# A change to a kernel

A Trainium2 kernel in raw Bass. Each change is traced through the code before it is run; then its result is given, and at the end why.

## The inputs

From the reference program:

~~~python
kernel_name = 'mk_sandwich_d1_jaxref_r8_21e0ab'
~~~

The reference program's inputs, by name, type and shape:

~~~text
L0_attn_x: float32 [4, 1024, 128]
L0_attn_Wq: float32 [128, 128]
L0_attn_bq: float32 [128]
L0_attn_Wk: float32 [128, 128]
L0_attn_bk: float32 [128]
L0_attn_Wv: float32 [128, 128]
L0_attn_bv: float32 [128]
L0_attn_Wo: float32 [128, 128]
L0_attn_bo: float32 [128]
L0_ffn_Wq: float32 [128, 128]
L0_ffn_bq: float32 [128]
L0_ffn_Wk: float32 [128, 128]
L0_ffn_bk: float32 [128]
L0_ffn_Wv: float32 [128, 128]
L0_ffn_bv: float32 [128]
L0_ffn_Wo: float32 [128, 128]
L0_ffn_bo: float32 [128]
L0_ffn_ln1_g: float32 [128]
L0_ffn_ln1_b: float32 [128]
L0_ffn_ln2_g: float32 [128]
L0_ffn_ln2_b: float32 [128]
L0_ffn_gate_w: float32 [128, 8]
L0_ffn_gate_b: float32 [8]
L0_ffn_W1: float32 [8, 128, 512]
L0_ffn_b1: float32 [8, 512]
L0_ffn_W2: float32 [8, 512, 128]
L0_ffn_b2: float32 [8, 128]
~~~

## The kernel

This version passes the check below. Parts that the changes do not touch are left out, as marked.

~~~python
from contextlib import ExitStack
import concourse.bass as bass
from concourse import mybir
F32 = mybir.dt.float32
F32R = mybir.dt.float32r
BF16 = mybir.dt.bfloat16
ALU = mybir.AluOpType
ACT = mybir.ActivationFunctionType
AX = mybir.AxisListType
P = 128
D = 128
B, T = 4, 1024
TB = T // P
NT = B * TB
H, DH = 16, 8
GH = 4
G = H // GH
S = B * G
HW = P // GH
SCALE = DH ** -0.5
EPS = 1e-5
E, FF = 8, 512
FT = FF // P
HALF = 512
HQ = HALF // P
BIG = -1.0e30
ROW_MAX = 3 * DH + 2
# ... lines 28 to 32 left out
PROBS = 4
# ... lines 34 to 39 left out
PART_ROWS = 3 * DH
REST_ROWS = 4
FIXED_ROWS = REST_ROWS * H + REST_ROWS + 2
EARLY_GROUPS = 2
# ... lines 44 to 81 left out
SECOND = dict(JOIN, x1=8, **{k: 9 + v for k, v in GROUP.items()})
ENTER_BLOCK = dict(JOIN, gain=8, w=9, turn=11, turned=11, high=12, low=13, logits=15, gate=15)
# ... lines 84 to 89 stand in the diff
              "dve": ("recip", "y", "stats1", "stats2", "turned", "values", "q_out", "k_out", "gate", "soft", "probs", "pick0",
                      "pick1", "pos"),
# ... lines 92 to 96 left out
FIRST_GROUPS = 4
def row_steps():
    out = {}
    def put(slot, at, table, stage, n):
        for name, k in table.items():
            step = at + k
            s = slot
            while step >= plan_of(s).nq:
                step -= plan_of(s).nq
                s += 1
            out.setdefault((s, step), []).append((name, s, (stage, n)))
# ... lines 108 to 113 left out
    for b in range(B - 1):
        put(S + 4 * b + 4, 0, BATCH, "batch", B + b)
# ... lines 116 to 121 stand in the diff
            put(S + k, 10, {"beta": 0}, "beta", k // 2)
    return out
def program():
    rows = row_steps()
# ... lines 126 to 170 left out
        rows = slice(HW * j, HW * j + PART_ROWS)
# ... lines 172 to 174 left out
def put_group(sp, put, query, key, n, split):
    b, h = n // 2, n % 2
    tokens = slice(h * HALF, (h + 1) * HALF)
    for c in range(3):
        rows = slice(c * DH, (c + 1) * DH)
        sp.dma_start(query[b, :, rows, tokens], split["q", QUERY_PARTS[c]][:, :].bitcast(F32)).then_inc(put, 16)
        sp.dma_start(key[b, :, rows, tokens], split["k", KEY_PARTS[c]][:, :].bitcast(F32)).then_inc(put, 16)
def three(pe, out, a, b, start=True, stop=True):
    pe.matmul(out, a[0], b[0], start=start, stop=False)
    pe.matmul(out, a[0], b[1], start=False, stop=False)
# ... lines 185 to 191 stand in the diff
            return ctx.enter_context(nc.sbuf_tensor(f"at_{name}", shape, dt))
        def sem(name):
            return ctx.enter_context(nc.semaphore(f"at_{name}"))
        def bank(name):
            return ctx.enter_context(nc.psum_tensor(f"at_{name}", [P, HALF], F32))
        probs = [sb(f"probs{i}", [P, GH, HALF]) for i in range(PROBS)]
# ... lines 198 to 202 left out
        osb = sb("osb", [P, 2, HALF])
        a_bank = [bank(f"a{i}") for i in range(A_BANKS)]
# ... lines 205 to 211 stand in the diff
        rstd = [sb(f"rstd{k}", [P, HQ]) for k in (1, 2)]
# ... lines 213 to 216 left out
        logits, exped = sb("logits", [P, TB, E]), sb("exped", [P, TB, E])
# ... lines 218 to 222 left out
        o_read, o_put = sem("o_read"), [sem(f"o_put{i}") for i in range(2)]
# ... lines 224 to 227 left out
        den_landed, inverse_put, heads_landed = sem("den_landed"), sem("inverse_put"), sem("heads_landed")
        put, scattered, gw_made = sem("put"), sem("scattered"), sem("gw_made")
# ... lines 230 to 239 left out
        place = {step: k for k, step in enumerate(ring)}
        row_order = [(what,) + n for what, s, n in steps if what in ENGINE_OF]
        row_number = {}
        for who in row_done:
# ... lines 244 to 249 left out
        def done(eng, semaphore, kind, s, n, per=1):
            if (s, n) in number.get(kind, {}):
                eng.wait_ge(semaphore, per * number[kind][s, n])
        def after(eng, name, key):
            r = (name,) + key
            if r in row_number:
                eng.wait_ge(row_done[ENGINE_OF[name]], row_number[r])
# ... lines 257 to 266 left out
        def bank_of(step):
            return a_bank[place[step] % A_BANKS]
        def block_of(x, n):
            return x[:, n * HQ:(n + 1) * HQ, :]
        def pair_of(b):
            return slice(b * TB, (b + 1) * TB)
# ... lines 273 to 403 left out
        def _(dve):
            counted = [0]
            R = routing
            def then(op):
                counted[0] += 1
                op.then_inc(dve_inner, 1)
                dve.wait_ge(dve_inner, counted[0])
# ... lines 411 to 417 left out
            def rows_step(step):
                what, s, n = step
                stage, k = n
                r = (what,) + n
                if what == "recip":
                    c = count_before("recip", r)
# ... lines 424 to 430 stand in the diff
                    last_use(dve, "w", r)
                    return dve.tensor_tensor(y[:, :, :], tiles(bank_of(("project", s, n))),
                                             row(bo[1 if stage == "enter" else 0]), ALU.add)
# ... lines 434 to 445 left out
                    return dve.tensor_copy(t32[:, :], bank_of(("turn", s, n))[:, :])
# ... lines 447 to 471 left out
                    then(dve.tensor_reduce(R["top"][:, :], logits[:, :, :], AX.X, ALU.max))
                    return dve.tensor_tensor(logits[:, :, :], logits[:, :, :], R["top"][:, :, None].broadcast_to(wide),
                                             ALU.subtract)
                if what == "probs":
                    after(dve, "exp", n)
                    then(dve.tensor_reduce(R["total"][:, :], exped[:, :, :], AX.X, ALU.add))
                    then(dve.reciprocal(R["total"][:, :], R["total"][:, :]))
                    return dve.tensor_tensor(R["probs"][:, :, :], exped[:, :, :],
                                             R["total"][:, :, None].broadcast_to(wide), ALU.mult)
                if what in ("pick0", "pick1"):
                    c = int(what[-1])
                    after(dve, ("probs", "pick0")[c], n)
# ... lines 484 to 493 stand in the diff
                    qt, kh, heads, w = plan_of(s).chunks[n]
# ... lines 495 to 525 left out
        def _(pool):
            counted = [0]
            def then(op):
                counted[0] += 1
                op.then_inc(pool_inner, 1)
                pool.wait_ge(pool_inner, counted[0])
# ... lines 532 to 556 left out
            def rows_step(step):
# ... lines 558 to 593 left out
                if what == "beta":
                    need("norm2b", ("second", k))
                    last = [q for q in (("turn", "second", k),) if q in row_number]
                    pool.wait_ge(row_done["pe"], row_number[last[0]])
                    passed()
                    return binary(block_of(kept_u, k), block_of(kept_u, k), row(rows["ln1_b"]), ALU.add)
# ... lines 600 to 606 stand in the diff
                    free("logits", r)
# ... lines 608 to 661 left out
        def _(sp):
            def rows_step(step):
                what, s, n = step
                stage, k = n
# ... lines 666 to 678 stand in the diff
                    half = slice(h * HALF, (h + 1) * HALF)
                    sp.wait_ge(inverse_put, 16 * (l * B + b + 1))
                    last_use(sp, "heads_t", r)
                    sp.dma_start(num_in[:, :], by_head[l][b, :, 0:DH, half]).then_inc(heads_landed, 16)
                    sp.dma_start(inv_in[:, :],
                                 inverses[l][b, :, None, half].broadcast_to([H, DH, HALF])).then_inc(heads_landed, 16)
# ... lines 685 to 714 left out
            for step in steps:
# ... lines 716 to 735 left out
                elif what == "oev":
                    l, b, g = place_of(s)
                    done(sp, o_read, "oev", s, n)
                    if s >= 1:
                        sp.wait_ge(o_put[n], 16 * s)
                    sp.dma_start(sums[l][b, g, :, n * HALF:(n + 1) * HALF], osb[:, n, :]).then_inc(o_put[n], 16)
                elif ENGINE_OF.get(what) == "sp":
                    rows_step(step)
# ... lines 744 to 776 stand in the diff
    "pe": {"turn": 1.38, "values": 2.43, "k": 2.82, "q": 2.84},
# ... lines 778 to 783 left out
        def sb(name, shape, dt=F32):
            return ctx.enter_context(nc.sbuf_tensor(f"first_{name}", shape, dt))
        def sem(name):
            return ctx.enter_context(nc.semaphore(f"first_{name}"))
# ... lines 788 to 795 left out
        put = sem("put")
        turned32 = [sb(f"turned32_{i}", [P, HALF]) for i in range(2)]
        normed = [sb(f"normed{i}", [P, HQ, D]) for i in range(4)]
        stats = [sb(f"stats{i}", [P, HQ, 6]) for i in range(2)]
        mean_var = [sb(f"mean_var{i}", [P, HQ, 2]) for i in range(2)]
        root = [sb(f"root{i}", [P, HQ]) for i in range(2)]
        scale = [sb(f"scale{i}", [P, HQ]) for i in range(2)]
        shift = [sb(f"shift{i}", [P, HQ]) for i in range(2)]
# ... lines 804 to 809 left out
        def after(eng, who, step, n):
            if n >= 0:
                eng.wait_ge(made[who, step], n + 1)
# ... lines 813 to 940 left out
TILE = HALF
REGION = NT * P + TILE
TILES = 2 * NT * P // TILE + E - 1
SPARE = E * REGION
XS_ROWS = SPARE + (E - 1) * TILE
TABLE = {"region": 0, "full": E, "lower": 2 * E, "tile": 2 * E + E * E, "tile_row": 2 * E + E * E + TILES}
TABLE_COLS = 2 * E + E * E + 2 * TILES
# ... lines 948 to 958 stand in the diff
    "dve": {"mix": .61, "stats1": .76, "scale1": .98, "gain": 1.42, "add_w": 1.83, "stats2": 2.19, "scale2": 2.59,
# ... lines 960 to 966 stand in the diff
    "dve": ("lo0", "lo1", "rows_out-2", "x_lo+1", "lo2", "lo3"),
# ... lines 968 to 974 stand in the diff
        for step in TILE_STEPS.get(who, ()):
            name, shift = (step[:-2], int(step[-2:])) if step[-2] in "+-" else (step, 0)
# ... lines 977 to 984 stand in the diff
        def sem(name):
            return ctx.enter_context(nc.semaphore(f"t_{name}"))
        def bank(name):
            return ctx.enter_context(nc.psum_tensor(f"t_bank_{name}", [P, HALF], F32))
        def two(name, shape, dt=F32):
            return [sb(f"{name}{i}", shape, dt) for i in range(2)]
        def two_sems(name):
# ... lines 992 to 1002 stand in the diff
        chosen, spread, pos_f, weight = R["chosen"], R["spread"], R["pos_f"], R["weight"]
        top, total, probs, seen, pos = R["top"], R["total"], R["probs"], R["seen"], R["pos"]
        moved, before_all = sb("moved", [P, E]), sb("before_all", [P, 2, NT])
        out_pos = sb("out_pos", [P, 2, NT], mybir.dt.uint32)
        count, filled = sb("count", [P, E]), sb("filled", [P, E])
# ... lines 1008 to 1012 left out
        route = sb("route", [P, 2 * TILES + E], mybir.dt.int32)
# ... lines 1014 to 1026 left out
        l_mv = [two(f"l_mv{k}", [P, HQ, 2]) for k in (1, 2)]
        l_root = [two(f"l_root{k}", [P, HQ]) for k in (1, 2)]
        l_scale = [two(f"l_scale{k}", [P, HQ]) for k in (1, 2)]
        l_shift = [two(f"l_shift{k}", [P, HQ]) for k in (1, 2)]
        h_bank = [bank(f"h{i}") for i in range(FT)]
        y_bank, x_bank, o_bank, g_bank = bank("y"), bank("x"), bank("o"), bank("g")
# ... lines 1033 to 1050 stand in the diff
        out_placed = sem("out_placed")
        def after(eng, stage, who, step, n):
            if (stage, step, n) in number[who]:
                eng.wait_ge(done[who], number[who][stage, step, n])
        def chain(eng, who, op):
            counted[who] += 1
            op.then_inc(inner[who], 1)
            eng.wait_ge(inner[who], counted[who])
        def tiles(x):
            return x[:, :].rearrange("p (t c) -> p t c", t=HQ)
        def row(x):
# ... lines 1062 to 1090 stand in the diff
                             x_rows[:, 0:HQ, :]).then_inc(fill_put, 16)
# ... lines 1092 to 1097 stand in the diff
                sp.dma_start(ys[t * TILE:(t + 1) * TILE, :].rearrange("(t p) d -> p t d", p=P),
                             y_tok[t % 2][:, :, :]).then_inc(y_stored[t % 2], 16)
# ... lines 1100 to 1128 left out
        def _(pe):
# ... lines 1130 to 1132 left out
            for stage, step, n in order["pe"]:
# ... lines 1134 to 1140 left out
                elif step == "turn":
                    after(pe, "enter", "dve", "w", n)
                    after(pe, "enter", "dve", "w_lo", n - 2)
                    for t in range(HQ):
                        mm = pe.transpose(turn_bank[i][:, t * P:(t + 1) * P], kept_u[:, n * HQ + t, :], ident[:, :])
# ... lines 1146 to 1168 stand in the diff
                    for t in range(HQ):
                        mm = pe.transpose(x_bank[:, t * P:(t + 1) * P], x_tok[i][:, t, :], ident[:, :])
# ... lines 1171 to 1185 left out
                elif step == "back":
                    after(pe, "tile", "act", "y_out", n)
                    after(pe, "tile", "dve", "rows_out", n - 1)
                    for t in range(HQ):
                        mm = pe.transpose(o_bank[:, t * P:(t + 1) * P], y_t[i][:, t * P:(t + 1) * P], ident[:, :])
                mm.then_inc(done["pe"], 1)
        @block.scalar
        def _(act):
# ... lines 1194 to 1206 stand in the diff
                elif step == "w_hi":
                    after(act, "enter", "pe", "turn", n)
                    after(act, "enter", "pe", "logits", n - 2 if i else n - 1)
# ... lines 1210 to 1217 stand in the diff
                    op = act.activation(x_t[0][i][:, :], x_bank[:, :], ACT.Identity)
# ... lines 1219 to 1252 left out
        def _(dve):
            def then(op):
                chain(dve, "dve", op)
# ... lines 1256 to 1261 left out
                return op
# ... lines 1263 to 1273 stand in the diff
                then(dve.tensor_tensor(steps8[:, :, :], tiles_of[:, None, :].broadcast_to([P, E, E]),
                                       col("lower", E * E).rearrange("p (a b) -> p a b", a=E), ALU.mult))
                then(dve.tensor_reduce(upto[:, :], steps8[:, :, :], AX.X, ALU.add))
                then(dve.tensor_tensor(passed_by[:, :, 1:E + 1], col("tile", TILES)[:, :, None].broadcast_to([P, TILES, E]),
                                       upto[:, None, :].broadcast_to([P, TILES, E]), ALU.is_ge))
                then(dve.tensor_reduce(expert_f[:, :], passed_by[:, :, 1:E + 1], AX.X, ALU.add))
                then(dve.tensor_tensor(scratch[:, :, :], passed_by[:, :, 1:E + 1],
                                       tiles_of[:, None, :].broadcast_to([P, TILES, E]), ALU.mult))
                then(dve.tensor_reduce(before_f[:, :], scratch[:, :, :], AX.X, ALU.add))
                then(dve.scalar_tensor_tensor(first_f[:, :], expert_f[:, :], float(REGION), col("tile_row", TILES),
                                              ALU.mult, ALU.add))
                then(dve.scalar_tensor_tensor(first_f[:, :], before_f[:, :], -float(TILE), first_f[:, :],
                                              ALU.mult, ALU.add))
                then(dve.tensor_copy(route[:, 0:TILES], first_f[:, :]))
                then(dve.tensor_scalar(expert_f[:, :], expert_f[:, :], float(E - 1), None, ALU.min))
                dve.tensor_copy(route[:, TILES:2 * TILES], expert_f[:, :]).then_inc(routed, 1)
                then(dve.tensor_tensor(one_hot[:, :, :], passed_by[:, :, 0:E], passed_by[:, :, 1:E + 1], ALU.subtract))
                then(dve.tensor_tensor(bias_parts[:, :, :, :],
                                       one_hot[:, :, None, :].broadcast_to([P, TILES, FT + 1, E]),
                                       biases[:, None, :, :].broadcast_to([P, TILES, FT + 1, E]), ALU.mult))
                dve.tensor_reduce(bias[:, :, :], bias_parts[:, :, :, :], AX.X, ALU.add).then_inc(bias_made, 1)
                then(dve.tensor_tensor(moved[:, :], upto[:, :], tiles_of[:, :], ALU.subtract))
                then(dve.scalar_tensor_tensor(moved[:, :], moved[:, :], float(TILE), col("region", E),
                                              ALU.mult, ALU.subtract))
                then(dve.tensor_tensor(spread[:, :, :, :], chosen[:, :, :, :],
                                       moved[:, None, None, :].broadcast_to([P, 2, NT, E]), ALU.mult))
                then(dve.tensor_reduce(before_all[:, :, :], spread[:, :, :, :], AX.X, ALU.add))
                then(dve.tensor_tensor(pos_f[:, :, :], pos_f[:, :, :], before_all[:, :, :], ALU.add))
                dve.tensor_copy(out_pos[:, :, :], pos_f[:, :, :]).then_inc(out_placed, 1)
# ... lines 1303 to 1307 left out
            for stage, step, n in order["dve"]:
                i = n % 2
                if step == "y":
                    after(dve, "enter", "pe", "project", n)
                    after(dve, "enter", "dve", "w", n - 2)
# ... lines 1313 to 1324 stand in the diff
                elif step == "w":
                    after(dve, "enter", "dve", "gain", n)
                    op = dve.tensor_tensor(block_of(kept_u, n), y[i][:, :, :], block_of(kept_u, n), ALU.add)
                elif step == "w_lo":
                    after(dve, "enter", "act", "w_hi", n)
                    after(dve, "enter", "pe", "logits", n - 2 if i else n - 1)
                    op = dve.tensor_tensor(w_t[1][i][:, :], turn_bank[i][:, :], w_t[0][i][:, :].bitcast(F32),
# ... lines 1332 to 1359 stand in the diff
                        continue
# ... lines 1361 to 1406 left out
                op.then_inc(done["dve"], 1)
        @block.gpsimd
        def _(pool):
            pool.memset(passed_by[:, :, 0:1], 1.0).then_inc(cleared, 1)
            def passed():
                pool.sem_inc(inner["pool"], 1)
            def add_shift():
                after(pool, "enter", "pe", "turn", NBLK - 1)
                passed()
                pool.wait_ge(scattered, 16 * 2 * TB)
                passed()
                for n in range(NBLK):
                    pool.tensor_tensor(block_of(kept_u, n), block_of(kept_u, n), row(rows["ln2_b"]),
                                       ALU.add).then_inc(shifted, 1)
# ... lines 1421 to 1435 stand in the diff
                                                    in_=kept_u[:, t, :], in_offset=None).then_inc(scattered, 16)
                    if n == NBLK - 1:
                        add_shift()
                elif step == "gather":
                    if n == 0:
                        for s, last in zip(y_stored, (TILES + 1, TILES)):
                            pool.wait_ge(s, 16 * (last // 2))
# ... lines 1443 to 1452 left out
def build(nc, x, w, consts, out):
    with ExitStack() as ctx:
        def sb(name, shape, dt=F32):
            return ctx.enter_context(nc.sbuf_tensor(name, shape, dt))
        def sem(name):
            return ctx.enter_context(nc.semaphore(name))
        query = [nc.dram_tensor(f"query{i}", [B, H, PART_ROWS, T], F32, kind="Internal").ap() for i in range(2)]
        key = [nc.dram_tensor(f"key{i}", [B, H, PART_ROWS, T], F32, kind="Internal").ap() for i in range(2)]
        sums = [nc.dram_tensor(f"sums{i}", [B, G, P, T], F32, kind="Internal").ap() for i in range(2)]
        inverses = [nc.dram_tensor(f"inverses{i}", [B, H, T], F32, kind="Internal").ap() for i in range(2)]
        by_head = [t.rearrange("b g (j r) t -> b (g j) r t", r=HW) for t in sums]
        dens = [[t[b, :, DH, :].rearrange("h (c t) -> h c t", t=P) for b in range(B)] for t in by_head]
# ... lines 1465 to 1467 left out
        xs = nc.dram_tensor("expert_rows", [XS_ROWS, D], F32, kind="Internal").ap()
# ... lines 1469 to 1474 stand in the diff
        rank = sb("rank", [P, E])
# ... lines 1476 to 1478 left out
        pow_cols = sb("pow_cols", [P, 4])
        gate_w = sb("gate_w", [P, E])
        gate_b = sb("gate_b", [P, E])
        tri = sb("tri", [P, 2, P])
        table = sb("table", [P, TABLE_COLS])
        b1, b2 = sb("b1", [E, FF]), sb("b2", [E, D])
        biases = sb("biases", [P, FT + 1, E])
        gw = [sb(f"gw_{k}", [P, E], F32R) for k in ("hi", "lo")]
        routing = {k: sb(f"route_{k}", [P] + shape, dt) for k, shape, dt in (
            ("chosen", [2, NT, E], F32), ("spread", [2, NT, E], F32), ("weight", [2, NT], F32), ("pos_f", [2, NT], F32),
            ("seen", [NT + 1, E], F32), ("probs", [TB, E], F32), ("key", [TB, E], F32), ("either", [TB, E], F32),
            ("place", [TB, E], F32), ("top", [TB], F32), ("total", [TB], F32), ("pos", [2, NT], mybir.dt.uint32))}
        w_parts = [nc.dram_tensor(f"w_parts{m}", [E, P, 2, FF], F32, kind="Internal").ap() for m in range(2)]
        early = ExitStack()
        def sb_early(name, shape, dt=F32):
            return early.enter_context(nc.sbuf_tensor(name, shape, dt))
# ... lines 1495 to 1502 left out
        wo = [sb_early("wo0", [P, D]), wo1]
        bv = [sb_early(f"bv{i}", [P, D]) for i in range(2)]
        bo0 = sb_early("bo0", [P, D])
        late = {(m, k): [sb_early(f"late_{m}_{k}{i}", [P, HALF], F32R) for i in range(FIRST_GROUPS - EARLY_GROUPS)]
                for m in "qk" for k in ("hi", "lo")}
        sides = ("L0_attn_", "L0_ffn_")
        with ExitStack() as c2:
# ... lines 1510 to 1595 left out
            def weights(eng):
                eng.wait_ge(w_split, 6)
# ... lines 1598 to 1600 left out
            first_rows(nc, x_rows, query[0], key[0], rests[0], loaded, fq, km, tokens, wv[0], bv[0], wqk[0], bqk[0],
                       pow_cols[:, 0:1], pow_cols[:, 3:4], ident, late, extra)
# ... lines 1603 to 1612 stand in the diff
        "L0_ffn_ln2_b", "L0_ffn_gate_w", "L0_ffn_gate_b", "L0_ffn_W1", "L0_ffn_b1", "L0_ffn_W2",
# ... lines 1614 to 1626 left out
        "rank": np.tile(np.arange(E, 0, -1, dtype=np.float32), (P, 1)),
        "pow_cols": np.tile(np.array([EPS, -0.5, np.e, 0.0], np.float32), (P, 1)),
        "tri": np.stack([(lane[:, None] < lane[None, :]).astype(np.float32), np.ones((P, P), np.float32)], 1),
        "table": np.tile(np.concatenate([REGION * np.arange(E), TILE * np.arange(E),
                                         np.tril(np.ones((E, E))).ravel(), np.arange(TILES),
                                         TILE * np.arange(TILES)]).astype(np.float32), (P, 1)),
# ... lines 1633 to 1655 left out
~~~

## The check

Each version is built for the chip and then run in the instruction-level simulator with its race detector on. The run must end, and the outputs must be finite and agree with the reference within bounds. A version can fail by a data race, a semaphore race, a deadlock, NaN or inf, wrong values, a read of memory that it has not written, or a refusal by the build. The simulator fills memory that was never written with NaN and refuses most reads of bytes that still belong to an earlier tile.

## Change 1, to the kernel above

~~~diff
--- before.py
+++ after.py
@@ -84,6 +84,7 @@
 ENTER_PAIR = dict(soft=17, exp=18, probs=20, pick0=21, pick1=22, seen=23, rank=25, pos=25,
                   **{f"scatter{i}": 27 + i for i in range(2 * TB)})
 BATCH = {"den_in": 0, "recip": 4, "inv_put": 5}
+HALF_BATCH = {"den_in": 0, "recip": 1, "inv_put": 1}
 WEIGHTS = {"w_in": 0, "w_hi": 4, "w_lo": 5, "w_put": 8}
 ROW_ENGINE = {"pe": ("project", "turn", "values_mm", "q", "k", "logits", "rank"),
               "act": ("exp",),
@@ -116,6 +117,8 @@
         for i in range(2):
             put(S + 4 * b + 4, 8 + 12 * i, ENTER_BLOCK, "enter", 2 * b + i)
         put(S + 4 * b + 4, 20, ENTER_PAIR, "pair", b)
+    put(2 * S - 1, 8, HALF_BATCH, "half", 2 * B - 1)
+    put(2 * S - 1, 10, {"heads_in": 0, "heads_t": 3}, "enter", 2 * B - 2)
     for k in range(S):
         put(S + k, 0, WEIGHTS, "weights", k)
         if k % 2 == 0:
@@ -185,7 +188,7 @@
     return pe.matmul(out, a[1], b[0], start=False, stop=stop)
 def attend(nc, loaded, query, key, rests, tokens, sums, by_head, dens, inverses, inverse_rows, ident, half_ident,
            half_mask, km, fq, x_rows, kept_u, wo, bo, wv, bv, wqk, bqk, rows, gate_w, gate_b, gw, tri, rank, table, pows, W1,
-           W2, w_parts, routing, xs, late, late_put):
+           W2, w_parts, routing, xs, late, late_put, heads_t):
     steps = program()
     with ExitStack() as ctx:
         def sb(name, shape, dt=F32):
@@ -205,7 +208,7 @@
         b_bank = [bank(f"b{i}") for i in range(B_BANKS)]
         pv_bank = bank("pv")
         den, inverse = sb("den", [P, P]), sb("inverse", [P, P])
-        num_in, inv_in, heads_t = sb("num_in", [P, HALF]), sb("inv_in", [P, HALF]), sb("heads_t", [P, HALF])
+        num_in, inv_in = sb("num_in", [P, HALF]), sb("inv_in", [P, HALF])
         y, normed = sb("y", [P, HQ, D]), sb("normed", [P, HQ, D])
         stats = [sb(f"stats{k}", [P, HQ, 6]) for k in (1, 2)]
         mean_var = [sb(f"mean_var{k}", [P, HQ, 2]) for k in (1, 2)]
@@ -424,7 +427,8 @@
                     dve.wait_ge(den_landed, 16 * (c + 1))
                     if c:
                         dve.wait_ge(inverse_put, 16 * c)
-                    return dve.reciprocal(inverse[:, :], den[:, :])
+                    part = slice(0, H * HQ if stage == "half" else P)
+                    return dve.reciprocal(inverse[part, :], den[part, :])
                 if what == "y":
                     after(dve, "project", n)
                     last_use(dve, "x1", r)
@@ -484,10 +488,10 @@
                     if c:
                         then(dve.scalar_tensor_tensor(R["probs"][:, :, :], chosen[:, 0, at, :], -4.0, R["probs"][:, :, :],
                                                       ALU.mult, ALU.add))
-                    return pick(dve, then, R, rank, c, at)
+                    return pick(dve, then, R, rank, c, at, slice(0, TB))
                 if what == "pos":
                     after(dve, "rank", n)
-                    return positions(dve, then, R, table, bank_of(("rank", s, n)), k)
+                    return positions(dve, then, R, table, bank_of(("rank", s, n))[:, 0:TB * E], at, slice(0, TB))
             for step in steps:
                 what, s, n = step
                 if what == "a":
@@ -600,7 +604,7 @@
                 if what == "seen":
                     need("pick1", n)
                     free("rank", r)
-                    return count_chosen(pool, then, routing, k)
+                    return count_chosen(pool, then, routing, pair_of(k), slice(0, TB))
                 if what == "high":
                     need("turned", n)
                     free("k", r)
@@ -666,13 +670,20 @@
                 r = (what,) + n
                 if what == "den_in":
                     l, b = k // B, k % B
-                    for semaphore in o_put:
-                        sp.wait_ge(semaphore, 16 * (k + 1) * G)
+                    sp.wait_ge(o_put[0], 16 * (k + 1) * G)
                     last_use(sp, "recip", r)
+                    if stage == "half":
+                        sp.dma_start(den[0:H * HQ, :], dens[l][b][:, 0:HQ, :]).then_inc(den_landed, 16)
+                        return
+                    sp.wait_ge(o_put[1], 16 * (k + 1) * G)
                     sp.dma_start(den[:, :], dens[l][b]).then_inc(den_landed, 16)
                 elif what == "inv_put":
                     l, b = k // B, k % B
                     after(sp, "recip", n)
+                    if stage == "half":
+                        sp.dma_start(inverses[l][b].rearrange("h (c t) -> h c t", t=P)[:, 0:HQ, :],
+                                     inverse[0:H * HQ, :]).then_inc(inverse_put, 16)
+                        return
                     sp.dma_start(inverse_rows[l][b], inverse[:, :]).then_inc(inverse_put, 16)
                 elif what == "heads_in":
                     l, b, h = int(stage == "enter"), k // 2, k % 2
@@ -744,33 +755,34 @@
             for semaphore in o_put:
                 sp.wait_ge(semaphore, 16 * SLOTS)
             sp.wait_ge(parts_put, 32 * S)
-            sp.wait_ge(inverse_put, 16 * (2 * B - 1))
+            sp.wait_ge(inverse_put, 16 * 2 * B)
             sp.wait_ge(put, PUTS * len(puts))
             sp.wait_ge(scattered, 16 * 2 * TB * (B - 1))
-def pick(dve, then, R, rank, c, at):
-    wide = [P, TB, E]
+def pick(dve, then, R, rank, c, at, part):
+    probs, key, top = R["probs"][:, part, :], R["key"][:, part, :], R["top"][:, part]
+    wide = [P, part.stop - part.start, E]
     weight = R["weight"][:, c, at]
-    then(dve.tensor_reduce(weight, R["probs"][:, :, :], AX.X, ALU.max))
-    then(dve.tensor_tensor(R["key"][:, :, :], R["probs"][:, :, :],
-                           weight.rearrange("p (t a) -> p t a", a=1).broadcast_to(wide), ALU.is_equal))
-    then(dve.tensor_tensor(R["key"][:, :, :], R["key"][:, :, :], rank[:, None, :].broadcast_to(wide), ALU.mult))
-    then(dve.tensor_reduce(R["top"][:, :], R["key"][:, :, :], AX.X, ALU.max))
-    return dve.tensor_tensor(R["chosen"][:, c, at, :], R["key"][:, :, :], R["top"][:, :, None].broadcast_to(wide),
+    then(dve.tensor_reduce(weight, probs, AX.X, ALU.max))
+    then(dve.tensor_tensor(key, probs, weight.rearrange("p (t a) -> p t a", a=1).broadcast_to(wide), ALU.is_equal))
+    then(dve.tensor_tensor(key, key, rank[:, None, :].broadcast_to(wide), ALU.mult))
+    then(dve.tensor_reduce(top, key, AX.X, ALU.max))
+    return dve.tensor_tensor(R["chosen"][:, c, at, :], key, top.rearrange("p (t a) -> p t a", a=1).broadcast_to(wide),
                              ALU.is_equal)
-def count_chosen(eng, then, R, b):
-    at = slice(b * TB, (b + 1) * TB)
-    then(eng.tensor_tensor(R["either"][:, :, :], R["chosen"][:, 0, at, :], R["chosen"][:, 1, at, :], ALU.add))
-    for t in range(b * TB, (b + 1) * TB):
-        op = eng.tensor_tensor(R["seen"][:, t + 1, :], R["seen"][:, t, :], R["either"][:, t - b * TB, :], ALU.add)
-        if t < (b + 1) * TB - 1:
+def count_chosen(eng, then, R, at, part):
+    then(eng.tensor_tensor(R["either"][:, part, :], R["chosen"][:, 0, at, :], R["chosen"][:, 1, at, :], ALU.add))
+    for t in range(at.start, at.stop):
+        op = eng.tensor_tensor(R["seen"][:, t + 1, :], R["seen"][:, t, :], R["either"][:, part.start + t - at.start, :],
+                               ALU.add)
+        if t < at.stop - 1:
             then(op)
     return op
-def positions(dve, then, R, table, ranks, b):
-    at = slice(b * TB, (b + 1) * TB)
-    then(dve.tensor_tensor(R["place"][:, :, :], ranks[:, 0:TB * E].rearrange("p (t e) -> p t e", e=E),
-                           table[:, 0:E][:, None, :].broadcast_to([P, TB, E]), ALU.add))
+def positions(dve, then, R, table, ranks, at, part):
+    k = part.stop - part.start
+    place = R["place"][:, part, :]
+    then(dve.tensor_tensor(place, ranks.rearrange("p (t e) -> p t e", e=E),
+                           table[:, 0:E][:, None, :].broadcast_to([P, k, E]), ALU.add))
     then(dve.tensor_tensor(R["spread"][:, :, at, :], R["chosen"][:, :, at, :],
-                           R["place"][:, None, :, :].broadcast_to([P, 2, TB, E]), ALU.mult))
+                           place.rearrange("p (a t) e -> p a t e", a=1).broadcast_to([P, 2, k, E]), ALU.mult))
     then(dve.tensor_reduce(R["pos_f"][:, :, at], R["spread"][:, :, at, :], AX.X, ALU.add))
     return dve.tensor_copy(R["pos"][:, :, at], R["pos_f"][:, :, at])
 ONLY_SPLIT = {
@@ -948,11 +960,11 @@
 NBLK = NT // HQ
 NPAIR = NBLK // 2
 ENTER = {
-    "pe": {"project": 0, "turn": 3.52, "logits": 4.17, "rank": 5.11},
-    "act": {"root": 3.34, "centre": 4.22, "w_hi": 4.8, "exp": 5.43},
-    "dve": {"y": 2.53, "stats": 3.29, "scale": 3.67, "gain": 4.43, "w": 4.52, "w_lo": 5.03, "gate": 5.47,
-            "probs": 5.91, "pos": 6.16},
-    "pool": {"heads_t": 2.51, "scatter": 10.27},
+    "pe": {"project": 0, "turn": .9, "logits": 1.15, "rank": 2.2},
+    "act": {"centre": .65, "w_hi": 1.0, "exp": 1.7},
+    "dve": {"y": .3, "stats": .4, "shift": .55, "gain": .8, "w": .85, "w_lo": 1.05, "gate": 1.6, "probs": 1.9,
+            "pick1": 2.1, "pos": 2.45},
+    "pool": {"heads_t": 0, "rstd": .5, "scatter": 2.5},
 }
 LEAVE = {
     "act": {"weigh": .39, "root1": .61, "norm1": .92, "root2": 2.22, "norm2": 2.46},
@@ -960,7 +972,6 @@
             "out": 3.34},
     "pool": {"gather": 0},
 }
-IN_PAIRS = ("logits", "rank", "exp", "gate", "probs", "pos", "scatter")
 TILE_STEPS = {
     "pe": ("h0", "h1", "h2", "h3", "turn_x+1", "back-2", "y-1"),
     "act": ("y_out-2", "gelu0", "gelu1", "hi0", "gelu2", "hi1", "gelu3", "x_hi+1", "hi2", "hi3"),
@@ -968,7 +979,7 @@
 }
 def block_order(table, who, blocks):
     return [(step, n) for _, step, n in sorted((n + at, step, n) for step, at in table.get(who, {}).items()
-                                               for n in blocks if step not in IN_PAIRS or n % 2)]
+                                               for n in blocks)]
 def tile_order(who):
     out = []
     for i in range(-1, TILES + 2):
@@ -977,8 +988,8 @@
             if 0 <= i + shift < TILES:
                 out.append((name, i + shift))
     return out
-def sparse_tail(nc, heads, kept_u, x_rows, out_v, wo, bo, rows, gw, gate_b, b1, b2, biases, ident, tri, rank, table, eps,
-                w_parts, routing, xs):
+def sparse_tail(nc, heads, kept_u, x_rows, out_v, wo, bo, rows, gw, gate_b, b1, b2, biases, ident, tri, rank, table, pows,
+                w_parts, routing, xs, heads_before):
     with ExitStack() as ctx:
         def sb(name, shape, dt=F32):
             return ctx.enter_context(nc.sbuf_tensor(f"t_{name}", shape, dt))
@@ -992,11 +1003,13 @@
             return [sem(f"{name}{i}") for i in range(2)]
         ys = nc.dram_tensor("expert_out", [TILES * TILE, D], F32, kind="Internal").ap()
         sums, dens, inverses = heads
-        num_in, inv_in, heads_t = two("num_in", [P, HALF]), two("inv_in", [P, HALF]), two("heads_t", [P, HALF])
-        den, inverse = sb("den", [P, P]), sb("inverse", [P, P])
+        eps = pows["eps"]
+        num_in, inv_in, heads_last = sb("num_in", [P, HALF]), sb("inv_in", [P, HALF]), sb("heads_t", [P, HALF])
+        heads_t = (heads_before, heads_last)
+        den, inverse = sb("den", [H * HQ, P]), sb("inverse", [H * HQ, P])
         y = two("y", [P, HQ, D])
         stats, mean_var = two("stats", [P, HQ, 6]), two("mean_var", [P, HQ, 2])
-        root, scale, shift = two("root", [P, HQ]), two("scale", [P, HQ]), two("shift", [P, HQ])
+        scale, shift = two("scale", [P, HQ]), two("shift", [P, HQ])
         w_t = [two(f"w_t_{k}", [P, HALF], F32R) for k in ("hi", "lo")]
         logits, exped = sb("logits", [P, 2 * HQ, E]), sb("exped", [P, 2 * HQ, E])
         R = routing
@@ -1033,18 +1046,19 @@
         project_bank, turn_bank = h_bank[0:2], h_bank[2:4]
         order = {}
         for who in ("pe", "act", "dve", "pool"):
-            order[who] = ([("enter",) + s for s in block_order(ENTER, who, range(NBLK - 2, NBLK))] + [("tile",) + s for s in tile_order(who)]
+            order[who] = ([("enter",) + s for s in block_order(ENTER, who, range(NBLK - 2, NBLK))
+                           if s != ("heads_t", NBLK - 2)] + [("tile",) + s for s in tile_order(who)]
                           + [("leave",) + s for s in block_order(LEAVE, who, range(NBLK))])
         signals = {who: [s for s in l if s[1] not in ("scatter", "gather")] for who, l in order.items()}
         number = {who: {s: i + 1 for i, s in enumerate(l)} for who, l in signals.items()}
         done = {who: sem(f"{who}_done") for who in order}
         inner = {who: sem(f"{who}_inner") for who in ("act", "dve", "pool")}
         counted = {who: 0 for who in inner}
-        heads_landed = two_sems("heads_landed")
+        heads_landed = sem("heads_landed")
         den_landed, inverted, inverse_put = sem("den_landed"), sem("inverted"), sem("inverse_put")
         cleared = sem("cleared")
         scattered, spare_put, fill_put = sem("scattered"), sem("spare_put"), sem("fill_put")
-        counts_made, routed = sem("counts_made"), sem("routed")
+        counts_made, fills_made, routed = sem("counts_made"), sem("fills_made"), sem("routed")
         x_landed, w1_landed, w2_landed = two_sems("x_landed"), two_sems("w1_landed"), two_sems("w2_landed")
         y_stored, gathered, stored = two_sems("y_stored"), two_sems("gathered"), two_sems("stored")
         shifted, bias_made, turned = sem("shifted"), sem("bias_made"), sem("turned")
@@ -1062,29 +1076,29 @@
             return x[:, None, :].broadcast_to([P, HQ, D])
         def block_of(x, n):
             return x[:, n * HQ:(n + 1) * HQ, :]
-        def pair_of(n):
-            return slice((n // 2) * 2 * HQ, (n // 2 + 1) * 2 * HQ)
+        def tiles_in(n):
+            return slice(n * HQ, (n + 1) * HQ)
+        def part_of(n):
+            return slice(n % 2 * HQ, (n % 2 + 1) * HQ)
+        def columns_of(n):
+            return slice(n % 2 * HQ * E, (n % 2 + 1) * HQ * E)
         def col(name, n):
             return table[:, TABLE[name]:TABLE[name] + n]
         block = ctx.enter_context(nc.Block())
         @block.sync
         def _(sp):
-            def load_heads(n):
-                i, b = n % 2, n // 2
-                half = slice(n % 2 * HALF, (n % 2 + 1) * HALF)
-                after(sp, "enter", "pool", "heads_t", n - 2)
-                sp.dma_start(num_in[i][:, :], sums[b, :, 0:DH, half]).then_inc(heads_landed[i], 16)
-                sp.dma_start(inv_in[i][:, :],
-                             inverses[b, :, None, half].broadcast_to([H, DH, HALF])).then_inc(heads_landed[i], 16)
-            sp.dma_start(den[:, :], dens[B - 1]).then_inc(den_landed, 16)
+            last = slice(HQ, 2 * HQ)
+            sp.dma_start(den[:, :], dens[B - 1][:, last, :]).then_inc(den_landed, 16)
             sp.wait_ge(inverted, 1)
-            sp.dma_start(inverses[B - 1].rearrange("h (c t) -> (h c) t", t=P), inverse[:, :]).then_inc(inverse_put, 16)
+            sp.dma_start(inverses[B - 1].rearrange("h (c t) -> h c t", t=P)[:, last, :],
+                         inverse[:, :]).then_inc(inverse_put, 16)
+            sp.dma_start(num_in[:, :], sums[B - 1, :, 0:DH, HALF:T]).then_inc(heads_landed, 16)
             sp.wait_ge(inverse_put, 16)
-            for n in range(NBLK - 2, NBLK):
-                load_heads(n)
+            sp.dma_start(inv_in[:, :],
+                         inverses[B - 1, :, None, HALF:T].broadcast_to([H, DH, HALF])).then_inc(heads_landed, 16)
             sp.dma_start(xs[SPARE:XS_ROWS, :].rearrange("(t p) d -> p t d", p=P),
                          x_rows[:, 0:HQ * (E - 1), :]).then_inc(spare_put, 16)
-            sp.wait_ge(routed, 1)
+            sp.wait_ge(fills_made, 1)
             for e in range(E):
                 at = sp.value_load(route[0:1, 2 * TILES + e:2 * TILES + e + 1], min_val=0, max_val=SPARE - TILE)
                 sp.dma_start(xs[bass.ds(at, TILE), :].rearrange("(t p) d -> p t d", p=P),
@@ -1092,6 +1106,7 @@
             sp.wait_ge(scattered, 16 * 2 * TB)
             sp.wait_ge(spare_put, 16)
             sp.wait_ge(fill_put, 16 * E)
+            sp.wait_ge(routed, 1)
             firsts, experts = {}, {}
             def store_tile(t):
                 after(sp, "tile", "dve", "rows_out", t)
@@ -1146,23 +1161,19 @@
                 elif step == "logits":
                     after(pe, "enter", "dve", "w_lo", n)
                     after(pe, "enter", "dve", "gate", n - 2)
-                    for t in range(2 * HQ):
-                        at = slice(t % HQ * P, (t % HQ + 1) * P)
-                        mm = three(pe, g_bank[:, t * E:(t + 1) * E], [m[t // HQ][:, at] for m in w_t],
-                                   [m[:, :] for m in gw])
+                    for t in range(HQ):
+                        mm = three(pe, g_bank[:, (i * HQ + t) * E:(i * HQ + t + 1) * E],
+                                   [m[i][:, t * P:(t + 1) * P] for m in w_t], [m[:, :] for m in gw])
                 elif step == "rank":
-                    after(pe, "enter", "dve", "probs", n)
-                    after(pe, "enter", "dve", "pos", n - 2)
-                    pe.matmul(y_bank[:, 0:2 * HQ * E], tri[:, 0, :], R["either"][:, :, :].rearrange("p t e -> p (t e)"),
-                              start=True, stop=False)
-                    mm = pe.matmul(y_bank[:, 0:2 * HQ * E], tri[:, 1, :],
-                                   seen[:, pair_of(n), :].rearrange("p t e -> p (t e)"), start=False, stop=True)
+                    after(pe, "enter", "dve", "pick1", n)
                     if n == NBLK - 1:
-                        mm.then_inc(done["pe"], 1)
-                        after(pe, "enter", "dve", "gate", n)
                         pe.matmul(g_bank[:, 0:E], tri[:, 1, :], seen[:, NT, :], start=True,
                                   stop=True).then_inc(counts_made, 1)
-                        continue
+                    ranks = y_bank[:, columns_of(n)]
+                    pe.matmul(ranks, tri[:, 0, :], R["either"][:, part_of(n), :].rearrange("p t e -> p (t e)"),
+                              start=True, stop=False)
+                    mm = pe.matmul(ranks, tri[:, 1, :], seen[:, tiles_in(n), :].rearrange("p t e -> p (t e)"),
+                                   start=False, stop=True)
                 elif step == "turn_x":
                     pe.wait_ge(x_landed[i], 16 * (n // 2 + 1))
                     after(pe, "tile", "dve", "x_lo", n - 1)
@@ -1194,13 +1205,13 @@
             for stage, step, n in order["act"]:
                 i = n % 2
                 if step.startswith("root"):
-                    at = dict(root=(mean_var, root, "stats", "scale"), root1=(l_mv[0], l_root[0], "stats1", "scale1"),
+                    at = dict(root1=(l_mv[0], l_root[0], "stats1", "scale1"),
                               root2=(l_mv[1], l_root[1], "stats2", "scale2"))[step]
                     after(act, stage, "dve", at[2], n)
                     after(act, stage, "dve", at[3], n - 2)
                     op = act.activation(at[1][i][:, :], at[0][i][:, :, 1], ACT.Sqrt, bias=eps)
                 elif step == "centre":
-                    after(act, "enter", "dve", "scale", n)
+                    after(act, "enter", "dve", "shift", n)
                     for t in range(HQ):
                         op = act.activation(y[i][:, t, :], y[i][:, t, :], ACT.Identity, bias=shift[i][:, t:t + 1],
                                             scale=scale[i][:, t:t + 1])
@@ -1210,8 +1221,7 @@
                     op = act.activation(w_t[0][i][:, :], turn_bank[i][:, :], ACT.Identity)
                 elif step == "exp":
                     after(act, "enter", "dve", "gate", n)
-                    after(act, "enter", "dve", "probs", n - 2)
-                    op = act.activation(exped[:, :, :], logits[:, :, :], ACT.Exp)
+                    op = act.activation(exped[:, part_of(n), :], logits[:, part_of(n), :], ACT.Exp)
                 elif step == "x_hi":
                     after(act, "tile", "pe", "turn_x", n)
                     after(act, "tile", "pe", "h3", n - 2)
@@ -1263,11 +1273,12 @@
             def scale_shift(rt, mv, sc, sh):
                 then(dve.reciprocal(sc[:, :], rt[:, :]))
                 return dve.scalar_tensor_tensor(sh[:, :], mv[:, :, 0], -1.0, sc[:, :], ALU.mult, ALU.mult)
-            def route_tiles():
+            def route_fills():
                 dve.wait_ge(counts_made, 1)
                 then(dve.tensor_copy(count[:, :], g_bank[:, 0:E]))
                 then(dve.tensor_tensor(filled[:, :], count[:, :], col("region", E), ALU.add))
-                then(dve.tensor_copy(route[:, 2 * TILES:2 * TILES + E], filled[:, :]))
+                dve.tensor_copy(route[:, 2 * TILES:2 * TILES + E], filled[:, :]).then_inc(fills_made, 1)
+            def route_tiles():
                 then(dve.tensor_tensor(steps8[:, :, :], count[:, :, None].broadcast_to([P, E, E]),
                                        col("full", E)[:, None, :].broadcast_to([P, E, E]), ALU.is_gt))
                 then(dve.tensor_reduce(tiles_of[:, :], steps8[:, :, :], AX.X, ALU.add))
@@ -1313,12 +1324,11 @@
                     op = dve.tensor_tensor(y[i][:, :, :], tiles(project_bank[i]), row(bo), ALU.add)
                 elif step == "stats":
                     after(dve, "enter", "dve", "y", n)
-                    after(dve, "enter", "dve", "scale", n - 2)
                     op = layer_stats(lambda t: y[i][:, t, :], stats[i], mean_var[i])
-                elif step == "scale":
-                    after(dve, "enter", "act", "root", n)
-                    after(dve, "enter", "act", "centre", n - 2)
-                    op = scale_shift(root[i], mean_var[i], scale[i], shift[i])
+                elif step == "shift":
+                    after(dve, "enter", "pool", "rstd", n)
+                    op = dve.scalar_tensor_tensor(shift[i][:, :], mean_var[i][:, :, 0], -1.0, scale[i][:, :],
+                                                  ALU.mult, ALU.mult)
                 elif (stage, step) == ("enter", "gain"):
                     after(dve, "enter", "act", "centre", n)
                     op = dve.tensor_tensor(y[i][:, :, :], y[i][:, :, :], row(rows["ln1_g"]), ALU.mult)
@@ -1332,28 +1342,34 @@
                                            ALU.subtract)
                 elif step == "gate":
                     after(dve, "enter", "pe", "logits", n)
-                    after(dve, "enter", "dve", "probs", n - 2)
-                    then(dve.tensor_tensor(logits[:, :, :],
-                                           g_bank[:, 0:2 * HQ * E].rearrange("p (t e) -> p t e", e=E),
-                                           gate_b[:, None, :].broadcast_to([P, 2 * HQ, E]), ALU.add))
-                    then(dve.tensor_reduce(top[:, :], logits[:, :, :], AX.X, ALU.max))
-                    op = dve.tensor_tensor(logits[:, :, :], logits[:, :, :],
-                                           top[:, :, None].broadcast_to([P, 2 * HQ, E]), ALU.subtract)
+                    part = part_of(n)
+                    wide = [P, HQ, E]
+                    then(dve.tensor_tensor(logits[:, part, :], g_bank[:, columns_of(n)].rearrange("p (t e) -> p t e", e=E),
+                                           gate_b[:, None, :].broadcast_to(wide), ALU.add))
+                    then(dve.tensor_reduce(top[:, part], logits[:, part, :], AX.X, ALU.max))
+                    op = dve.tensor_tensor(logits[:, part, :], logits[:, part, :],
+                                           top[:, part].rearrange("p (t a) -> p t a", a=1).broadcast_to(wide), ALU.subtract)
                 elif step == "probs":
                     after(dve, "enter", "act", "exp", n)
-                    after(dve, "enter", "dve", "pos", n - 2)
-                    then(dve.tensor_reduce(total[:, :], exped[:, :, :], AX.X, ALU.add))
-                    then(dve.reciprocal(total[:, :], total[:, :]))
-                    then(dve.tensor_tensor(probs[:, :, :], exped[:, :, :],
-                                           total[:, :, None].broadcast_to([P, 2 * HQ, E]), ALU.mult))
-                    then(pick(dve, then, R, rank, 0, pair_of(n)))
-                    then(dve.scalar_tensor_tensor(probs[:, :, :], chosen[:, 0, pair_of(n), :], -4.0, probs[:, :, :],
+                    part = part_of(n)
+                    then(dve.tensor_reduce(total[:, part], exped[:, part, :], AX.X, ALU.add))
+                    then(dve.reciprocal(total[:, part], total[:, part]))
+                    then(dve.tensor_tensor(probs[:, part, :], exped[:, part, :],
+                                           total[:, part].rearrange("p (t a) -> p t a", a=1).broadcast_to([P, HQ, E]),
+                                           ALU.mult))
+                    op = pick(dve, then, R, rank, 0, tiles_in(n), part)
+                elif step == "pick1":
+                    after(dve, "enter", "dve", "probs", n)
+                    part = part_of(n)
+                    then(dve.scalar_tensor_tensor(probs[:, part, :], chosen[:, 0, tiles_in(n), :], -4.0, probs[:, part, :],
                                                   ALU.mult, ALU.add))
-                    then(pick(dve, then, R, rank, 1, pair_of(n)))
-                    op = count_chosen(dve, then, R, n // 2)
+                    then(pick(dve, then, R, rank, 1, tiles_in(n), part))
+                    op = count_chosen(dve, then, R, tiles_in(n), part)
                 elif step == "pos":
+                    if n == NBLK - 1:
+                        route_fills()
                     after(dve, "enter", "pe", "rank", n)
-                    op = positions(dve, then, R, table, y_bank, n // 2)
+                    op = positions(dve, then, R, table, y_bank[:, columns_of(n)], tiles_in(n), part_of(n))
                     if n == NBLK - 1:
                         op.then_inc(done["dve"], 1)
                         route_tiles()
@@ -1421,15 +1437,20 @@
             for stage, step, n in order["pool"]:
                 i = n % 2
                 if step == "heads_t":
-                    after(pool, "enter", "pe", "project", n - 2)
+                    pool.wait_ge(heads_landed, 32)
+                    pool.tensor_tensor(heads_t[i][:, :], num_in[:, :], inv_in[:, :],
+                                       ALU.mult).then_inc(done["pool"], 1)
+                elif step == "rstd":
+                    after(pool, "enter", "dve", "stats", n)
                     passed()
-                    pool.wait_ge(heads_landed[i], 32)
-                    pool.tensor_tensor(heads_t[i][:, :], num_in[i][:, :], inv_in[i][:, :],
-                                       ALU.mult).then_inc(done["pool"], 1)
+                    chain(pool, "pool", pool.tensor_tensor(scale[i][:, :], mean_var[i][:, :, 1],
+                                                           eps.broadcast_to([P, HQ]), ALU.add))
+                    pool.tensor_tensor(scale[i][:, :], scale[i][:, :], pows["half"].broadcast_to([P, HQ]),
+                                       ALU.pow).then_inc(done["pool"], 1)
                 elif step == "scatter":
                     after(pool, "enter", "dve", "pos", n)
                     passed()
-                    for t in range(n // 2 * 2 * HQ, (n // 2 + 1) * 2 * HQ):
+                    for t in range(n * HQ, (n + 1) * HQ):
                         for k in range(2):
                             pool.indirect_dma_start(out=xs[:, :],
                                                     out_offset=bass.IndirectOffsetOnAxis(ap=pos[:, k, t:t + 1], axis=0),
@@ -1469,6 +1490,7 @@
         loaded, late_put = sem("loaded"), sem("late_put")
         x_v = x.rearrange("b (t p) d -> p (b t) d", p=P)
         out_v = out.rearrange("b (t p) d -> p (b t) d", p=P)
+        heads_t = sb("heads_t", [P, HALF])
         x_rows = sb("x_rows", [P, NT, D])
         kept_u = sb("kept_u", [P, NT, D])
         ident = sb("ident", [P, P])
@@ -1603,10 +1625,10 @@
         pows = {k: pow_cols[:, i:i + 1] for i, k in enumerate(("eps", "half", "e", "zero"))}
         attend(nc, loaded, query, key, rests, tokens, sums, by_head, dens, inverses, inverse_rows, ident, half_ident, half_mask,
                km, fq, x_rows, kept_u, wo, (bo0, bo1), wv, bv, wqk, bqk, ln_rows, gate_w, gate_b, gw, tri, rank, table, pows,
-               w["L0_ffn_W1"], w["L0_ffn_W2"], w_parts, routing, xs, late, late_put)
+               w["L0_ffn_W1"], w["L0_ffn_W2"], w_parts, routing, xs, late, late_put, heads_t)
         early.close()
         sparse_tail(nc, (by_head[1], dens[1], inverses[1]), kept_u, x_rows, out_v, wo[1], bo1, ln_rows, gw, gate_b, b1,
-                    b2, biases, ident, tri, rank, table, pow_cols[:, 0:1], w_parts, routing, xs)
+                    b2, biases, ident, tri, rank, table, pows, w_parts, routing, xs, heads_t)
 _INS = ["L0_attn_x", "L0_attn_Wq", "L0_attn_bq", "L0_attn_Wk", "L0_attn_bk", "L0_attn_Wv", "L0_attn_bv",
         "L0_attn_Wo", "L0_attn_bo", "L0_ffn_Wq", "L0_ffn_bq", "L0_ffn_Wk", "L0_ffn_bk", "L0_ffn_Wv",
         "L0_ffn_bv", "L0_ffn_Wo", "L0_ffn_bo", "L0_ffn_ln1_g", "L0_ffn_ln1_b", "L0_ffn_ln2_g",
~~~

### Trace

1. Hunks in order.
 - Attend schedule: HALF_BATCH (den_in, recip, inv_put) at slot 31 from step 8, and heads_in/heads_t for block 6 from step 10.
 - `heads_t` becomes a build-level buffer passed to `attend` and `sparse_tail`.
 - `recip`, `den_in` and `inv_put` gain a half form on partitions 0..63.
 - `pick`, `count_chosen` and `positions` take a slice `part`.
 - Final wait `inverse_put` becomes 16 * 2 * B.
 - ENTER table is redone per block: no `root`, new Pool `rstd`, DVE `shift`, `pick1`. IN_PAIRS is dropped.
 - Tail buffers: single num_in/inv_in, den/inverse of 64 rows, one heads_landed, new `fills_made`.
 - SP head loads, PE logits/rank, ACT exp, DVE gate/probs/pos, Pool heads_t/rstd/scatter are rewritten.

2. Half batch counts. For k = 7, `sp.wait_ge(o_put[0], 16 * (k + 1) * G)` is 16*8*4 = 512, the n=0 store of all 32 slots. Could SP wait for a store it issues later? The position of `oev` in the program is left out, as is nq of slot 31, so nothing is charged. Seven full batches precede, so c = 7: `den_landed` 128, `inverse_put` 112 before the reciprocal. `heads_in` for k=6 has l=1, b=3 and waits for 16*8 = 128, supplied by the half put at step 9. The final wait of 128 matches eight puts.

3. Half shapes. `dens[l][b][:, 0:HQ, :]` is 16x4x128 = 8192 elements, and `den[0:64, :]` is 64x128 = 8192. The old load already paired a 3-D DRAM view with a 2-D SBUF one. The inverse store has the same sizes. Old `den` and `inverse` contents are protected by last_use (body unseen) and the wait of 16*c.

4. Shared `heads_t`. It is allocated before `early`, so `early.close()` does not free it. Tail block 6 uses i=0, `heads_before`, written in attend's block; block 7 uses `heads_last`. Pool's order filters out heads_t 6, so its number is absent and `after` emits no wait. The data crosses the end of attend's Block, as kept_u does. The first phase grows by 2 KiB and attend is level; the total cannot be formed.

5. Names in attend. `at` in `pos` is new there, while `pick0/1` already use it with no definition between their `after` and `if c:`. It is set in left-out lines ahead of both branches. The pool uses `pair_of(k)`, defined in attend.

6. Tail heads. SP loads the last half of den, waits `inverted`, stores the inverse, loads num_in, waits `inverse_put` 16, loads inv_in. heads_landed reaches 32 only when both DMAs are complete, and Pool waits for 32. Both inputs are therefore landed.

7. Tail orders with n = 6, 7.
 - DVE: y6, stats6, shift6, gain6, w6, w_lo6, y7, stats7, shift7, gate6, gain7, w7, probs6, w_lo7, pick1_6, pos6, gate7, probs7, pick1_7, pos7.
 - PE: project6, turn6, project7, logits6, turn7, logits7, rank6, rank7.
 - ACT: centre6, w_hi6, centre7, exp6, w_hi7, exp7.
 - Pool: rstd6, heads_t7, rstd7, scatter6, scatter7.
 No cycle: project7 needs heads_t7 behind rstd6, which needs stats6 from project6. w_lo7 needs w_hi7 behind exp6, which needs gate6, earlier on DVE.

8. Does logits7 collide in g_bank with gate6's read? PE waits for w_lo7, numbered after gate6 on DVE, and DVE is FIFO. Does rank7 collide in y_bank with pos6? It waits for pick1_7, after pos6. The start=True of the second block clears bits but not data, by the Trainium skill's PSUM page, and the first block's groups are finished. The counts matmul overwrites g_bank columns 0..7 after gate7. route_fills reads g_bank while the rank matmuls write y_bank, another bank.

9. Slices. Block 6 reads seen[24], left by attend's pair 2, and writes 25..28; block 7 writes 29..32. rank6 reads seen 24..27 and either 0..3; rank7 reads 28..31 and 4..7. Scatter issues 8 DMAs per block: 16*16 = 256 = `16 * 2 * TB`. The largest fill row start is 7*4608+4096 = SPARE-512, within max_val. `count` is chained before route_tiles reads it.

10. Pool `rstd`, n=6. Operands are SBUF, legal for Pool. The code is:
 `passed()`
 `chain(pool, "pool", pool.tensor_tensor(scale[i]..., mean_var..., eps..., ALU.add))`
 `pool.tensor_tensor(scale[i], scale[i], pows["half"]..., ALU.pow)`.
 `passed` is `pool.sem_inc(inner["pool"], 1)`. `chain` does `counted[who] += 1`, `op.then_inc(inner[who], 1)`, `eng.wait_ge(inner[who], counted[who])`. Does `passed` also advance `counted`? Its printed body is only the sem_inc. So inner["pool"] is 1 before the add, counted becomes 1, and the wait asks for 1, which is already met. The add's own increment would make 2. The wait does not hold the pow until the add has written scale[0].

11. Does anything else order the pair? Nothing stands between them; the `stats` wait is earlier. The GPSIMD page says completion does not hold back the next Pool instruction, and calls for the producer's semaphore where a different core wrote. Here each core reads its own partitions, so stale values on silicon are less clear. Yet the read of scale and the in-place write are ordered by no completed semaphore, and attend's Pool uses counted `then` waits for its dependent work. In the check this is an unordered read-after-write.

12. rstd7: the second `passed` can bring the value to 3, while counted = 2, so the wait for 2 can be met without add7. That leaves a second add and pow unordered, but it comes after the pair in rstd6. The removed path had `root` on ACT and a chained reciprocal on DVE, so it did not mix the two uses.

13. Weighing: the banks, counts and slices close where printed. The offset of one in inner["pool"] is certain on every schedule. It leaves `scale` unordered between add and pow at rstd6, before rstd7's wait, which can be met without add7. The forecast is a data race on the scale buffer.

Verdict before the run: it fails with a data race (chance of passing: 13 in 100).

### Result

The version failed with a data race.

~~~text
RaceCondition: Single-core race (core 0)
READ(t_scale0) without proper synchronization with prior op WRITE(t_scale0) which is Pool instruction #537, but this READ is only synchronized with Pool instructions through #536.
Prior Instruction I-26922 :  PL TensorTensor out=[dt.float32@t_scale0_set:[[4, 128], [1, 4]]] in=[dt.float32@t_mean_var0_set+1:[[8, 128], [2, 4]], dt.float32@pow_cols_set:[[4, 128], [0, 4]]] op=AluOpType.add  update:S[t_pool_inner]++1
Current Instruction I-26924 :  PL TensorTensor wait:S[t_pool_inner]>=1 out=[dt.float32@t_scale0_set:[[4, 128], [1, 4]]] in=[dt.float32@t_scale0_set:[[4, 128], [1, 4]], dt.float32@pow_cols_set+1:[[4, 128], [0, 4]]] op=AluOpType.pow  update:S[t_pool_done]++1
~~~

## Trying a fix

Step 10 found this: #537 is the add writing `t_scale0`, and the pow's `wait:S[t_pool_inner]>=1` counts the `sem_inc` of `passed`. Counting inside `passed` corrects step 12's second wait as well, and keeps every later `passed` and `chain` in step.

~~~diff
--- before.py
+++ after.py
@@ -1426,4 +1426,5 @@
             pool.memset(passed_by[:, :, 0:1], 1.0).then_inc(cleared, 1)
             def passed():
+                counted["pool"] += 1
                 pool.sem_inc(inner["pool"], 1)
             def add_shift():
~~~

The pow waits become 2 for block 6 and 4 for block 7, each needing its own add. The second `passed` waits for stats7, which follows shift6 on DVE and so the first pow; scatter's follows shift7. No early increment can fill either wait. No space changes. The remaining risk is a second fault in the reworked tail, such as a slice of routing or a PSUM bank, which this early stop hid. Chance of passing: 77 in 100.

The patched version passed the check.

The run confirms the counted `passed`, though the patched version was not run on a chip. The patch cures the fault: each `pow` now waits for its own add, as `chain` intended. It gives up no overlap beyond that and no part of the change. The calls in `add_shift` and the scatter step are now counted too, with no printed `chain` after them. No other printed place needs mending.

## Why change 1 failed

The rule comes from the message: the reader must be synchronized with the writing instruction, even on the same engine. A counted wait does that only when its target includes every increment that can come first. Before the change `passed()` was equally uncounted, but no printed Pool code in `sparse_tail` used `chain`.

On a chip, both instructions cover 128 partitions from the same start, so each Q7 core reads what it wrote itself. The GPSIMD reference says a core starts N+1 once it finishes its share of N, and places the stale read with a different core. This pair is thus likely only the checker's objection; not run.

The trace in hindsight. Step 10 decided it, and step 11 closed the way out: nothing else orders the pair.

Recounted and right: 512 in step 2, 8192 in step 3, the engine orders in step 7, and 256 and SPARE-512 in step 9.

Step 12's second fault follows from the code: after `passed` twice, a wait for 2 is met by the count alone, without the second add. The patched version lacks it, since that wait becomes 4. The failing run stopped earlier and did not show it.

Step 2's slot placement, step 3's last_use and step 5's `at` rested on left-out lines. The patched version's pass settles them for the simulator only. Step 11 left the chip open, which the message does not settle.

To carry over. When a change adds a counted wait to an engine whose semaphore is also raised by an uncounted helper such as `passed()`, add up, for each such wait, every increment that can come before it is met, and check that the target cannot be reached without the producing instruction.
